# A change to a kernel

A Trainium2 kernel in raw Bass. Each change is traced through the code before it is run; then its result is given, and at the end why.

## The inputs

From the reference program:

~~~python
kernel_name = 'mk_conv_seq_d4_conv_nhwc256_r4_2fbc25'
~~~

The reference program's inputs, by name, type and shape:

~~~text
x: float32 [8, 16, 16, 64]
L0_conv_wq: float32 [64, 8]
L0_conv_bq: float32 [8]
L0_conv_wk: float32 [64, 8]
L0_conv_bk: float32 [8]
L0_conv_wv: float32 [64, 64]
L0_conv_bv: float32 [64]
L1_conv_gn_scale: float32 [64]
L1_conv_gn_bias: float32 [64]
L1_conv_Wq: float32 [64, 64]
L1_conv_bq: float32 [64]
L1_conv_Wk: float32 [64, 64]
L1_conv_bk: float32 [64]
L1_conv_Wv: float32 [64, 64]
L1_conv_bv: float32 [64]
L1_conv_Wo: float32 [64, 64]
L1_conv_bo: float32 [64]
L2_conv_in_proj_w: float32 [192, 64]
L2_conv_in_proj_b: float32 [192]
L2_conv_out_w: float32 [64, 64]
L2_conv_out_b: float32 [64]
L2_conv_w1: float32 [256, 64]
L2_conv_b1: float32 [256]
L2_conv_w2: float32 [64, 256]
L2_conv_b2: float32 [64]
L2_conv_g1: float32 [64]
L2_conv_beta1: float32 [64]
L2_conv_g2: float32 [64]
L2_conv_beta2: float32 [64]
L3_conv_w1: float32 [1, 1, 64, 128]
L3_conv_b1: float32 [128]
L3_conv_g1: float32 [128]
L3_conv_be1: float32 [128]
L3_conv_m1: float32 [128]
L3_conv_v1: float32 [128]
L3_conv_w2: float32 [3, 3, 4, 128]
L3_conv_b2: float32 [128]
L3_conv_g2: float32 [128]
L3_conv_be2: float32 [128]
L3_conv_m2: float32 [128]
L3_conv_v2: float32 [128]
L3_conv_w3: float32 [1, 1, 128, 64]
L3_conv_b3: float32 [64]
~~~

## The kernel

This version passes the check below. Parts that the changes do not touch are left out, as marked.

~~~python
from contextlib import ExitStack
import concourse.bass as bass
from concourse import mybir
F32 = mybir.dt.float32
F32R = mybir.dt.float32r
ALU = mybir.AluOpType
ACT = mybir.ActivationFunctionType
AX = mybir.AxisListType
IMAGES, SIDE, CH = 8, 16, 64
TOK = SIDE * SIDE
PAIRS = IMAGES // 2
GROUPS = PAIRS // 2
BLK = TOK // 128
RC = CH // 8
HEADS, HD = 8, 8
DFF = 256
FH = DFF // 128
CM = 128
PAD = SIDE + 2
HEX_RUNS = [[(-1, 0), (0, 0), (1, 0)], [(0, -1), (0, 1)], [(1, -1), (-1, 1)]]
NB = sum(len(run) for run in HEX_RUNS)
EPS_GN, EPS_LN, EPS_BN = 1e-6, 1e-5, 1e-3
# ... lines 23 to 27 left out
COL = {"L0_conv_bq": 0, "L0_conv_bk": 1}
# ... lines 29 to 32 left out
COLS = COL["L2_conv_b1"] + FH
STRIPS, CONV_BLOCKS = 4, CM // 32
PACKS = {
# ... lines 36 to 41 left out
def pack_width(pack):
    return sum(n for _, n in PACKS[pack])
def build(nc, t, out):
    ctx = ExitStack()
    with ctx:
        def sb(name, *shape):
            return ctx.enter_context(nc.sbuf_tensor(name, list(shape), F32))
        def sem(name):
            return ctx.enter_context(nc.semaphore(name))
        low = [ctx.enter_context(nc.psum_tensor(f"bank{i}", [128, 512], F32)) for i in range(6)]
        duo = ctx.enter_context(nc.psum_tensor("duo", [128, 1024], F32))
        bank = [b[:, :] for b in low] + [duo[:, 0:512], duo[:, 512:1024]]
        S_BANK = bank[0:3]
        T_BANK = bank[3:5]
        O_BANK = bank[5]
        W_BANK = bank[6:8]
        CAST_BANKS = [(bank[0], bank[1]), (bank[2], bank[3])]
        D_BANK = bank[4:6]
        head_cast = sb("head_cast", 128, 2 * PAIRS, 128)
        head_cast_r = ctx.enter_context(nc.sbuf_tensor("head_cast_r", [128, 2 * PAIRS, 128], F32R))
# ... lines 62 to 66 left out
        table = {}
# ... lines 68 to 72 left out
        vcol, ident, centre = table["vcol"], table["ident"], table["centre"]
# ... lines 74 to 78 left out
        outc = sb("outc", 128, 128)
        w2c = sb("w2c", 128, FH, CH)
        cb = sb("cb", 128, 3)
# ... lines 82 to 86 left out
        centre_r = ctx.enter_context(nc.sbuf_tensor("centre_r", [128, 2, 128], F32R))
# ... lines 88 to 120 left out
        att_hi = ctx.enter_context(nc.sbuf_tensor("att_hi", [128, 2, NB, 64], F32R))
        att_lo = ctx.enter_context(nc.sbuf_tensor("att_lo", [128, 2, NB, 64], F32R))
        avsum = sb("avsum", 128, 2, NB // 2, TOK)
        w1_hi = ctx.enter_context(nc.sbuf_tensor("w1_hi", [128, DFF], F32R))
        w1_lo = ctx.enter_context(nc.sbuf_tensor("w1_lo", [128, DFF], F32R))
        xs = ctx.enter_context(nc.sbuf_tensor("xs", [128, GROUPS, 2, 512], F32R))
# ... lines 127 to 133 left out
        strips = sb("strips", 128, 2, CONV_BLOCKS, 2, PAD, SIDE)
        products = [qkprod[:, 0, :, :], qkprod[:, 1, :, :]] + [
            ffh[:, i, :, :, :].rearrange("p a b c -> p (a b c)")[:, 0:NB * TOK]
            .rearrange("p (k n) -> p k n", k=NB) for i in range(2)]
        c2out = ffh[:, 0, :, :, :]
        fin = xT[:, :, :].rearrange("p (g j) n -> p g (j n)", g=GROUPS)
        x_in = [sem(f"x_in{j}") for j in range(PAIRS)]
        tables_in = {p: sem(f"{p}_in") for p in PACKS}
        stored = sem("stored")
        zeros_ready = sem("zeros_ready")
        zeroed = sem("zeroed")
        consts = sem("consts")
        eps_ready = sem("eps_ready")
        pool_step = sem("pool_step")
        dve_step = sem("dve_step")
        qb8_ready = sem("qb8_ready")
        prep_ps = sem("prep_ps")
        prep_sb = sem("prep_sb")
        qk0_ps, q0_sb = sem("qk0_ps"), sem("q0_sb")
        kz0_act, kz0_dve = sem("kz0_act"), sem("kz0_dve")
        v0_ps, v0_sb = sem("v0_ps"), sem("v0_sb")
        scores_ps = sem("scores_ps")
        max_ready = sem("max_ready")
        exp_done = sem("exp_done")
        norm_done = sem("norm_done")
        probT_ps, probT_sb = sem("probT_ps"), sem("probT_sb")
        pv_ps = sem("pv_ps")
        attn_out = sem("attn_out")
        stats_sb, gstats_ps, gstats_sb = sem("stats_sb"), sem("gstats_ps"), sem("gstats_sb")
        gvar_ready, grs_ready = sem("gvar_ready"), sem("grs_ready")
        h_ready = sem("h_ready")
        qkv1_ps, q1_sb, k1_sb, v1_sb = sem("qkv1_ps"), sem("q1_sb"), sem("k1_sb"), sem("v1_sb")
        kv2_border = sem("kv2_border")
        qkv2_ps, q2_sb, k2_sb, v2_sb = sem("qkv2_ps"), sem("q2_sb"), sem("k2_sb"), sem("v2_sb")
        prod_dve, prod_pool = sem("prod_dve"), sem("prod_pool")
        hexs_ps, cast_r = sem("hexs_ps"), sem("cast_r")
        hex_shift, hex_exp = sem("hex_shift"), sem("hex_exp")
        att_f32, att_upper, att_lower = sem("att_f32"), sem("att_upper"), sem("att_lower")
        cast_ps, avprod_sb, avsum_sb = sem("cast_ps"), sem("avprod_sb"), sem("avsum_sb")
# ... lines 173 to 177 left out
        w1_split, x_upper, x_lower = sem("w1_split"), sem("x_upper"), sem("x_lower")
# ... lines 179 to 182 left out
        c3_ps, fin_sb = sem("c3_ps"), sem("fin_sb")
        def col(name, k=0):
            r = COL[name] + k
            return vcol[:, r:r + 1]
        def hexview(buf, j, run, rows=SIDE, row0=0):
            (q0, r0), (q1_, r1_) = run[0], run[1]
            step = (r1_ - r0) * PAD + (q1_ - q0)
            base = buf[:, j, 1 + r0 + row0:1 + r0 + row0 + rows, 1 + q0:1 + q0 + SIDE]
            a = [list(x) for x in base.ap]
            return bass.AP(tensor=base.tensor, offset=base.offset,
                           ap=[a[0], [step, len(run)]] + a[1:])
        def rep(ap, n):
            a = [list(x) for x in ap.ap]
            return bass.AP(tensor=ap.tensor, offset=ap.offset, ap=[a[0], [0, n]] + a[1:])
        def key_product(engine, j, r):
            k0, n = RUN_START[r], len(HEX_RUNS[r])
            return engine.tensor_tensor(
                products[j][:, k0:k0 + n, :].rearrange("p k (a b) -> p k a b", b=SIDE),
                rep(q2[:, j, :].rearrange("p (a b) -> p a b", b=SIDE), n),
                hexview(k2, j, HEX_RUNS[r]), ALU.mult)
        block = ctx.enter_context(nc.Block())
        NATT = 2 * IMAGES
        SLOTS = NATT + 3
        QK2_SLOTS, V2_SLOTS = (13, 15, 17, 18), (14, 16, 17, 18)
        L0_BANKS = (bank[6], bank[7], bank[5])
        WARM_UP = 1
        PREPARE = 3
        OUT_BANK = [O_BANK] * (NATT // 2 - 1) + [T_BANK[0]]
        PROJ2 = [(bank[6], bank[7], bank[6])] * 2 + [(bank[1], bank[2], bank[0])] * 2
        POOL_RUNS = [(0, 2), (0, 2), (2,), (2,)]
        RUN_START = [0, 3, 5]
        UNITS = [(0, 0), (1, 0), (0, 1), (1, 1), (2, 0), (2, 1), (3, 0), (3, 1)]
        LAST_UNIT = [3, 4, 6, 8]
        AFFINE = [("L2_conv_g1", "L2_conv_beta1"), ("L2_conv_g2", "L2_conv_beta2")]
        def flat(ap):
            return ap.rearrange("p a b -> p (a b)")
        def shift(engine, c, r, s):
            d, f = (slice(1, SIDE), slice(0, SIDE - 1)) if s == 0 else (slice(0, SIDE - 1), slice(1, SIDE))
            return engine.tensor_copy(strips[32 * s:32 * s + 32, c % 2, r, :, 1:1 + SIDE, d],
                                      strips[32:64, c % 2, r, :, 1:1 + SIDE, f])
        @block.sync
        def _(sp):
            xd = t["xT"].rearrange("p (j n) -> p j n", j=PAIRS)
            for j in (0, 1):
                sp.dma_start(xT[:, j, :], xd[:, j, :]).then_inc(x_in[j], 16)
            for j in (2, 3):
                sp.dma_start(xT[:, j, :], xd[:, j, :]).then_inc(x_in[j], 16)
            sp.dma_start(packed["p2"][:, :], t["p2"]).then_inc(tables_in["p2"], 16)
            for gr in range(GROUPS):
                sp.wait_ge(fin_sb, gr + 1)
                sp.dma_start(out[:, 512 * gr:512 * gr + 512], fin[:, gr, :]).then_inc(stored, 16)
            sp.wait_ge(stored, 16 * GROUPS)
        @block.gpsimd
        def _(pool):
            g = nc.gpsimd
            g.memset(flat(kz0[:, :, :]), 0.0).then_inc(zeroed, 1)
            g.memset(flat(kz1[:, :, :]), 0.0).then_inc(zeroed, 1)
            g.memset(strips[:, :, :, :, :, :].rearrange("p a b c d e -> p (a b c d e)"), 0.0)\
                .then_inc(zeroed, 1)
            g.memset(flat(head_cast[:, :, :]), 0.0).then_inc(pool_step, 1)
            g.memset(minus_half[:, :], -0.5).then_inc(pool_step, 1)
            g.memset(epsln[:, :], EPS_LN).then_inc(pool_step, 1)
# ... lines 245 to 248 left out
            g.affine_select(out=v, in_=v, compare_op=ALU.not_equal, fill=1.0, base=0,
                            pattern=[[-16, 2 * PAIRS], [-1, 16], [0, HD]], channel_multiplier=1)\
                .then_inc(consts, 1)
            pool.wait_ge(tables_in["p0"], 16)
            pool.wait_ge(zeros_ready, 1)
            for buf, k in ((k2, 1), (v2, 2)):
                for h in range(GROUPS):
                    g.tensor_scalar(buf[:, 2 * h:2 * h + 2, :, :].rearrange("p a b c -> p (a b c)"),
                                    zeros[:, :], col("in_proj_b", k), None, ALU.add).then_inc(kv2_border, 1)
            pool.wait_ge(bn_ready, 1)
            g.tensor_tensor(bnr[:, :], bnv[:, :], minus_half[:, 0:2], ALU.pow).then_inc(bn_ready, 1)
# ... lines 260 to 269 left out
            for m, (j, c) in enumerate(UNITS):
# ... lines 271 to 273 left out
                total, terms = [b.rearrange("p k (h c n) -> p k h c n", h=2, c=2)[:, :, :, c, :]
                                for b in (avsum[:, j % 2, :, :], products[j])]
                g.tensor_tensor(total, terms[:, 0:NB - 1:2, :, :], terms[:, 1:NB - 1:2, :, :], ALU.add)\
                    .then_inc(avsum_sb, 1)
        @block.scalar
        def _(act):
            s = nc.scalar
            for p in ("p0", "p1"):
                act.dma_start(packed[p][:, :], t[p]).then_inc(tables_in[p], 16)
            s.preload_act_table_set("natural_log_exp_and_others")
            act.wait_ge(tables_in["p0"], 16)
            s.activation(qb8[:, :], col("L1_conv_bq"), ACT.Copy, scale=CH ** -0.5).then_inc(qb8_ready, 1)
            act.wait_ge(zeroed, 1)
            def queries0(gr):
                act.wait_ge(qk0_ps, gr + 1)
                qb = L0_BANKS[0]
                s.activation(q0[:, gr, :], qb[:, 0:TOK], ACT.Relu, bias=col("L0_conv_bq")).then_inc(q0_sb, 1)
            def keys0(gr):
                kb = L0_BANKS[1]
                for n in range(2):
                    h = slice(32 * n, 32 * n + 32)
                    s.activation(kz0[h, 4 * gr + n, :], kb[h, 0:TOK], ACT.Relu,
                                 bias=col("L0_conv_bk")[h]).then_inc(kz0_act, 1)
            queries0(0)
            keys0(0)
            def exps(n):
                act.wait_ge(max_ready, n + 1)
                if n >= 3:
                    act.wait_ge(norm_done, BLK * (n - 2))
                for b in range(BLK):
                    s.activation(prob[:, n % 3, b, :], S_BANK[n % 3][:, b * TOK:(b + 1) * TOK], ACT.Exp,
                                 bias=nmax[:, n, b:b + 1], accum_out=rsum[:, n, b:b + 1]).then_inc(exp_done, 1)
            def copy_probT(n):
                act.wait_ge(probT_ps, n + 1)
                if n >= 4:
                    act.wait_ge(pv_ps, n // 2 - 1)
                s.activation(flat(probT[:, n % 4, :, :]), T_BANK[n % 2], ACT.Copy).then_inc(probT_sb, 1)
            def keys_queries1(j):
                if j == 0:
                    act.wait_ge(qb8_ready, 1)
                    act.wait_ge(zeroed, 2)
                act.wait_ge(qkv1_ps, 3 * j + 1)
                s.activation(q1[:, j, :], W_BANK[0][:, 0:TOK], ACT.Identity, bias=qb8[:, :],
                             scale=CH ** -0.5).then_inc(q1_sb, 1)
                act.wait_ge(qkv1_ps, 3 * j + 2)
                for i in range(2):
                    h = slice(64 * i, 64 * i + 64)
                    s.activation(kz1[h, 2 * j + i, :], W_BANK[1][h, 0:TOK], ACT.Identity,
                                 bias=col("L1_conv_bk")[h]).then_inc(k1_sb, 1)
            def values1(j):
                act.wait_ge(qkv1_ps, 3 * j + 3)
                s.activation(flat(v1[:, 2 * j:2 * j + 2, :]), W_BANK[0][:, 0:TOK], ACT.Copy).then_inc(v1_sb, 1)
            def keys_queries2(j):
                act.wait_ge(kv2_border, 4)
                act.wait_ge(qkv2_ps, 3 * j + 1)
                s.activation(q2[:, j, :], PROJ2[j][0][:, 0:TOK], ACT.Identity, bias=col("in_proj_b", 0))\
                    .then_inc(q2_sb, 1)
                act.wait_ge(qkv2_ps, 3 * j + 2)
                s.activation(k2[:, j, 1:1 + SIDE, 1:1 + SIDE],
                             PROJ2[j][1][:, 0:TOK].rearrange("p (a b) -> p a b", b=SIDE),
                             ACT.Identity, bias=col("in_proj_b", 1)).then_inc(k2_sb, 1)
            def values2(j):
                act.wait_ge(qkv2_ps, 3 * j + 3)
                s.activation(v2[:, j, 1:1 + SIDE, 1:1 + SIDE],
                             PROJ2[j][2][:, 0:TOK].rearrange("p (a b) -> p a b", b=SIDE),
                             ACT.Identity, bias=col("in_proj_b", 2)).then_inc(v2_sb, 1)
            for n in range(SLOTS):
                if n in (7, 9, 11, 13):
                    values1((n - 7) // 2)
                if n < NATT:
                    exps(n)
                if n == 1:
# ... lines 346 to 348 left out
                if n in (6, 8, 10, 12):
                    keys_queries1(n // 2 - 3)
                if 2 <= n <= NATT:
                    copy_probT(n - 2)
                if n == NATT:
                    copy_probT(n - 1)
                if n in QK2_SLOTS:
                    keys_queries2(QK2_SLOTS.index(n))
                if n in V2_SLOTS:
                    values2(V2_SLOTS.index(n))
            act.wait_ge(tables_in["p1"], 16)
            for i in range(2):
                for half in range(2):
                    h = slice(64 * half, 64 * half + 64)
                    ins = s.activation(centre_r[h, i, :], centre[64 * i:64 * i + 64, :], ACT.Copy)
            ins.then_inc(stacked, 1)
            for c in range(2):
                act.wait_ge(hex_shift, c + 1)
                s.activation(flat(sexp[:, c, :, :]), flat(sexp[:, c, :, :]), ACT.Exp,
                             scale=float(HD) ** -0.5).then_inc(hex_exp, 1)
                act.wait_ge(att_f32, c + 1)
                s.activation(flat(att_hi[:, c, :, :]), flat(att[:, c, :, :]), ACT.Copy).then_inc(att_upper, 1)
            def squares(n):
                if n < 2:
                    act.wait_ge(av_used, 2 * n + 2)
                else:
                    act.wait_ge(d_ps, n - 1)
                    act.wait_ge(var_ps, n - 1)
                s.activation(sq[:, n % 2, :], D_BANK[n % 2], ACT.Square, bias=cb[:, n // 2:n // 2 + 1])\
                    .then_inc(sq_sb, 1)
            def inverse_std(n):
                act.wait_ge(var_ps, n + 1)
                s.activation(lnv[:, n % 2, :], bank[6], ACT.Ln, bias=epsln[:, :]).then_inc(lnv_sb, 1)
                act.wait_ge(lnv_sb, n + 1)
                if n >= 2:
                    act.wait_ge(xhat_sb, n - 1)
                s.activation(rstd[:, n % 2, :], lnv[:, n % 2, :], ACT.Exp, scale=-0.5).then_inc(rstd_sb, 1)
            def relu_ff(gr):
                for h in range(FH):
                    act.wait_ge(ff_ps, 2 * FH * gr + h + 1)
                    s.activation(ffh[:, gr, h, 0, :], bank[h], ACT.Relu,
                                 bias=col("L2_conv_b1", h)).then_inc(ff_act, 1)
            def conv1_out(c):
                act.wait_ge(c1_ps, c + 1)
                if c == 0:
                    act.wait_ge(bn_ready, 3)
                    act.wait_ge(zeroed, 3)
                if c >= 2:
                    act.wait_ge(c2_ps, c - 1)
                for r in range(CONV_BLOCKS):
                    h = slice(32 * r, 32 * r + 32)
                    s.activation(strips[32:64, c % 2, r, :, 1:1 + SIDE, :],
                                 bank[c][h, :].rearrange("p (j a b) -> p j a b", j=2, b=SIDE),
                                 ACT.Relu, bias=bnsh[h, 0:1]).then_inc(c1_sb, 1)
            def conv2_out(c):
                act.wait_ge(c2_ps, c + 1)
                s.activation(c2out[:, c // 2, c % 2, :], bank[7 - c % 2], ACT.Relu,
                             bias=bnsh[:, 1:2]).then_inc(c2_sb, 1)
            squares(0)
# ... lines 408 to 425 left out
        def _(dve):
            v = nc.vector
            step = [0]
            def done(ins):
                step[0] += 1
                ins.then_inc(dve_step, 1)
                dve.wait_ge(dve_step, step[0])
            v.memset(zeros[:, :], 0.0).then_inc(zeros_ready, 1)
            dve.wait_ge(tables_in["p0"], 16)
            dve.wait_ge(zeroed, 1)
            def keys0(gr):
                dve.wait_ge(qk0_ps, gr + 1)
                for n in range(2, 4):
                    h = slice(32 * n, 32 * n + 32)
                    v.tensor_scalar(kz0[h, 4 * gr + n, :], L0_BANKS[1][h, 0:TOK],
                                    col("L0_conv_bk")[h], 0.0, ALU.add, ALU.max).then_inc(kz0_dve, 1)
            def values0(gr):
                dve.wait_ge(v0_ps, gr + 1)
                v.tensor_copy(flat(v0[:, 4 * gr:4 * gr + 4, :]), L0_BANKS[2]).then_inc(v0_sb, 1)
            keys0(0)
            values0(0)
            def maxes(n):
                dve.wait_ge(scores_ps, n + 1)
                v.tensor_reduce(nmax[:, n, :], S_BANK[n % 3].rearrange("p (b m) -> p b m", b=BLK),
                                AX.X, ALU.max, negate=True).then_inc(max_ready, 1)
            def normalise(n):
                dve.wait_ge(exp_done, BLK * (n + 1))
                done(v.reciprocal(rrec[:, n, :], rsum[:, n, :]))
                if n >= 2:
                    dve.wait_ge(probT_ps, n - 1)
                for b in range(BLK):
                    v.tensor_scalar(probn[:, n % 2, b, :], prob[:, n % 3, b, :], rrec[:, n, b:b + 1], None,
                                    ALU.mult).then_inc(norm_done, 1)
            def residual(p):
                j = p % PAIRS
                dve.wait_ge(pv_ps, p + 1)
                bias, src, dst = (col("L0_conv_bv"), xT, yT) if p < PAIRS else (cb[:, 2:3], yT, zT)
                v.scalar_tensor_tensor(out=dst[:, j, :], in0=OUT_BANK[p][:, 0:TOK], scalar=bias, in1=src[:, j, :],
                                       op0=ALU.add, op1=ALU.add).then_inc(attn_out, 1)
            def stats(j):
                dve.wait_ge(attn_out, j + 1)
                done(v.bn_stats(bnst[:, j, :], yT[:, j, :]))
                v.bn_aggr(mv[:, j, :], bnst[:, j, :]).then_inc(stats_sb, 1)
            def group_variance(j):
                dve.wait_ge(gstats_ps, j + 1)
                dve.wait_ge(eps_ready, 1)
                v.tensor_tensor(gmv[:, j, :], O_BANK[:, 0:3], epsgn[:, :], ALU.add).then_inc(gstats_sb, 1)
                dve.wait_ge(gstats_sb, j + 1)
                v.scalar_tensor_tensor(out=gvar[:, j:j + 1], in0=gmv[:, j, 2:3], scalar=gmv[:, j, 2:3],
                                       in1=gmv[:, j, 1:2], op0=ALU.mult, op1=ALU.add).then_inc(gvar_ready, 1)
            def group_norm(j):
                dve.wait_ge(grs_ready, j + 1)
                done(v.tensor_scalar(gsc[:, j:j + 1], grs[:, j:j + 1], col("L1_conv_gn_scale"), None, ALU.mult))
                done(v.scalar_tensor_tensor(out=gbi[:, j:j + 1], in0=gmv[:, j, 0:1], scalar=gsc[:, j:j + 1],
                                            in1=col("L1_conv_gn_bias"), op0=ALU.mult, op1=ALU.subtract))
                v.tensor_scalar(hT[:, j, :], yT[:, j, :], gsc[:, j:j + 1], gbi[:, j:j + 1],
                                ALU.mult, ALU.subtract).then_inc(h_ready, 1)
            def prepared():
                dve.wait_ge(prep_ps, 1)
                v.tensor_copy(wvo1[:, :], W_BANK[0][:, 0:128])
                v.tensor_copy(outc[:, :], W_BANK[0][:, 128:256])
                v.tensor_copy(flat(w2c[:, :, :]), W_BANK[0][:, 256:384])
                v.tensor_copy(cb[:, 0:2], W_BANK[0][:, 384:386])
                v.tensor_tensor(cb[:, 2:3], W_BANK[0][:, 386:387], col("L1_conv_bo"), ALU.add)\
                    .then_inc(prep_sb, 1)
            def batch_norm_variances():
                for k, nm in enumerate(("L3_conv_v1", "L3_conv_v2")):
                    ins = v.tensor_scalar(bnv[:, k:k + 1], col(nm), EPS_BN, None, ALU.add)
                ins.then_inc(bn_ready, 1)
            def batch_norm():
                dve.wait_ge(bn_ready, 2)
                for k, (gm, b, mn, be) in enumerate((("L3_conv_g1", "L3_conv_b1", "L3_conv_m1", "L3_conv_be1"),
                                                     ("L3_conv_g2", "L3_conv_b2", "L3_conv_m2", "L3_conv_be2"))):
                    v.tensor_tensor(bnv[:, k:k + 1], col(b), col(mn), ALU.subtract)
                    done(v.tensor_tensor(bninv[:, k:k + 1], bnr[:, k:k + 1], col(gm), ALU.mult))
                    ins = v.scalar_tensor_tensor(out=bnsh[:, k:k + 1], in0=bnv[:, k:k + 1],
                                                 scalar=bninv[:, k:k + 1], in1=col(be),
                                                 op0=ALU.mult, op1=ALU.add)
                ins.then_inc(bn_ready, 1)
            def key_products(j):
                dve.wait_ge(q2_sb, j + 1)
                dve.wait_ge(k2_sb, j + 1)
                for r in range(len(HEX_RUNS)):
                    if r not in POOL_RUNS[j]:
                        ins = key_product(v, j, r)
                ins.then_inc(prod_dve, 1)
            for n in range(SLOTS):
                if n < NATT:
                    maxes(n)
                if n in (5, 7, 9, 11):
                    group_variance((n - 5) // 2)
                if n in (6, 8, 10, 12):
                    group_norm((n - 6) // 2)
                if 1 <= n <= NATT:
                    normalise(n - 1)
                if n == 2:
                    keys0(1)
                if n == 3:
                    values0(1)
                if 4 <= n <= NATT and n % 2 == 0:
                    residual((n - 4) // 2)
                if n == NATT:
                    residual(n // 2 - 1)
                if n in (4, 6, 8, 10):
                    stats((n - 4) // 2)
                if n in V2_SLOTS:
                    key_products(V2_SLOTS.index(n))
                if n == 2:
                    batch_norm_variances()
                if n == PREPARE + 1:
                    prepared()
                if n == 13:
                    batch_norm()
                if n == 4:
                    v.tensor_copy(w1_hi[:, :], table["w1T"]).then_inc(w1_split, 1)
                if n == SLOTS - 1:
                    dve.wait_ge(w1_split, 1)
                    v.tensor_tensor(w1_lo[:, :], table["w1T"], w1_hi[:, :].bitcast(F32), ALU.subtract)\
                        .then_inc(w1_split, 1)
                    v.tensor_copy(flat(head_cast_r[:, :, :]), flat(head_cast[:, :, :])).then_inc(cast_r, 1)
            dve.wait_ge(hexs_ps, GROUPS)
            sc = duo[:, 0:NB * 128].rearrange("p (k c n) -> p c k n", k=NB, c=2)
            def maxima(c):
                return v.tensor_reduce(smax[:, c, :], sc[:, c, :, :].rearrange("p k n -> p n k"), AX.X, ALU.max)
            def less_maxima(c):
                v.tensor_tensor(sexp[:, c, :, :], sc[:, c, :, :], rep(smax[:, c, :], NB),
                                ALU.subtract).then_inc(hex_shift, 1)
            def sums(c):
                dve.wait_ge(hex_exp, c + 1)
                done(v.tensor_reduce(ssum[:, c, :], sexp[:, c, :, :].rearrange("p k n -> p n k"), AX.X, ALU.add))
            def weights(c):
                done(v.reciprocal(ssum[:, c, :], ssum[:, c, :]))
                v.tensor_tensor(att[:, c, :, :], sexp[:, c, :, :], rep(ssum[:, c, :], NB), ALU.mult)\
                    .then_inc(att_f32, 1)
            def lower_halves(c):
                dve.wait_ge(att_upper, c + 1)
                v.tensor_tensor(att_lo[:, c, :, :], att[:, c, :, :], att_hi[:, c, :, :].bitcast(F32),
                                ALU.subtract).then_inc(att_lower, 1)
# ... lines 564 to 592 left out
            for i in range(2):
                v.tensor_tensor(c1s[:, i, :], c1[:, i, :], bank[7][:, 0:128], ALU.mult)
            v.tensor_tensor(ctaps[:, :, :, :], ctap,
                            rep(bank[7][:, 128:256], 3).rearrange("p t (r m) -> p r t m", m=32), ALU.mult)\
                .then_inc(taps_ready, 1)
            def layer_norm(n):
                gr = n % 2
                dst, (gain, shift) = (x1, x2)[n // 2], AFFINE[n // 2]
                dve.wait_ge(rstd_sb, n + 1)
                v.scalar_tensor_tensor(out=xhat[:, gr, :], in0=D_BANK[gr], scalar=cb[:, n // 2:n // 2 + 1],
                                       in1=rstd[:, gr, :], op0=ALU.add, op1=ALU.mult).then_inc(xhat_sb, 1)
                dve.wait_ge(xhat_sb, n + 1)
                v.tensor_scalar(dst[:, gr, :], xhat[:, gr, :], col(gain), col(shift), ALU.mult, ALU.add)\
                    .then_inc(ln_out, 1)
            def halves(gr):
                dve.wait_ge(ln_out, gr + 1)
                for i in range(2):
                    own = slice(64 * i, 64 * i + 64)
                    v.tensor_copy(xs[own, gr, i, :], x1[own, gr, :]).then_inc(x_upper, 1)
                for i in range(2):
                    own, other = slice(64 * i, 64 * i + 64), slice(64 - 64 * i, 128 - 64 * i)
                    dve.wait_ge(x_upper, 2 * gr + i + 1)
                    v.tensor_tensor(xs[other, gr, i, :], x1[own, gr, :], xs[own, gr, i, :].bitcast(F32),
                                    ALU.subtract).then_inc(x_lower, 1)
            def relu_ff(gr):
                for h in range(FH):
                    dve.wait_ge(ff_ps, 2 * FH * gr + FH + h + 1)
                    v.tensor_scalar(ffh[:, gr, h, 1, :], bank[FH + h], col("L2_conv_b1", h), 0.0,
                                    ALU.add, ALU.max).then_inc(ff_dve, 1)
            def shifts(c):
                if c >= 2:
                    dve.wait_ge(c2_ps, c - 1)
                for r in range(CONV_BLOCKS):
                    dve.wait_ge(c1_sb, CONV_BLOCKS * c + r + 1)
                    shift(v, c, r, 0)
                    shift(v, c, r, 2).then_inc(shifted, 1)
            def finish(gr):
                dve.wait_ge(c3_ps, gr + 1)
                v.tensor_scalar(fin[:, gr, :], D_BANK[gr], col("L3_conv_b3"), 0.0, ALU.add, ALU.max)\
                    .then_inc(fin_sb, 1)
# ... lines 633 to 647 left out
        def _(pe):
            mm = nc.tensor.matmul
            pe.wait_ge(zeros_ready, 1)
            for _ in range(WARM_UP):
                mm(bank[0], zeros[:, 0:128], zeros[:, 0:512], start=True, stop=True)
            pe.wait_ge(tables_in["p0"], 16)
            def project0(gr):
                if gr:
                    pe.wait_ge(q0_sb, 1)
                    pe.wait_ge(kz0_act, 2)
                    pe.wait_ge(kz0_dve, 2)
                for j in range(2):
                    pe.wait_ge(x_in[2 * gr + j], 16)
                    for n in range(2):
                        ins = mm(L0_BANKS[n][64 * j:64 * j + 64, 0:TOK],
                                 table["wqk0"][:, 64 * n:64 * n + 64], xT[:, 2 * gr + j, :],
                                 start=True, stop=True)
                ins.then_inc(qk0_ps, 1)
            def project0_values(gr):
                if gr:
                    pe.wait_ge(v0_sb, 1)
                for j in range(2):
                    for b in range(BLK):
                        ins = mm(L0_BANKS[2][:, (2 * j + b) * 128:(2 * j + b + 1) * 128],
                                 xT[:, 2 * gr + j, b * 128:b * 128 + 128], table["wv0_bd"],
                                 start=True, stop=True)
                ins.then_inc(v0_ps, 1)
            project0(0)
            project0_values(0)
            def scores(n):
                if n >= 3:
                    pe.wait_ge(exp_done, BLK * (n - 2))
                if n < IMAGES:
                    pe.wait_ge(q0_sb, n // 4 + 1)
                    pe.wait_ge(kz0_act, 2 * (n // 4 + 1))
                    pe.wait_ge(kz0_dve, 2 * (n // 4 + 1))
# ... lines 684 to 689 left out
                for b in range(BLK):
                    ins = mm(S_BANK[n % 3][:, b * TOK:(b + 1) * TOK], q[:, b * 128:b * 128 + 128], k,
                             start=True, stop=True)
                ins.then_inc(scores_ps, 1)
            def transposes(n):
                pe.wait_ge(norm_done, BLK * (n + 1))
                if n >= 2:
                    pe.wait_ge(probT_sb, n - 1)
                for mb in range(BLK):
                    for b in range(BLK):
                        ins = nc.tensor.transpose(T_BANK[n % 2][:, mb * TOK + b * 128:mb * TOK + b * 128 + 128],
                                                  probn[:, n % 2, b, mb * 128:mb * 128 + 128], ident)
                ins.then_inc(probT_ps, 1)
            def attend(p):
                j = p % PAIRS
                pe.wait_ge(probT_sb, 2 * p + 2)
                if p == 0:
                    pe.wait_ge(v0_sb, 2)
                if 0 < p < NATT // 2 - 1:
                    pe.wait_ge(attn_out, p)
                if 0 < p <= PAIRS:
                    pe.wait_ge(gstats_sb, p)
                if p < PAIRS:
                    val = v0
                else:
                    pe.wait_ge(v1_sb, j + 1)
                    val = v1
                for mb in range(BLK):
                    for i in range(2):
                        ins = mm(OUT_BANK[p][64 * i:64 * i + 64, 0:TOK], val[:, 2 * j + mb, 64 * i:64 * i + 64],
                                 probT[:, (2 * p + i) % 4, mb, :], start=mb == 0, stop=mb == BLK - 1)
                ins.then_inc(pv_ps, 1)
            def prepare():
                pe.wait_ge(tables_in["p1"], 16)
                pe.wait_ge(tables_in["p2"], 16)
                pe.wait_ge(q0_sb, 2)
                b = W_BANK[0]
                mm(b[:, 0:128], table["wv1T_bd"], table["wo1_bd"], start=True, stop=True)
                mm(b[:, 128:256], table["outw_bd"], centre, start=True, stop=True)
                for h in range(FH):
                    mm(b[:, 256 + h * CH:256 + h * CH + CH], table["w2"][:, h * 128:h * 128 + 128],
                       centre[:, 0:CH], start=True, stop=True)
                for k, name in enumerate(("L2_conv_out_b", "L2_conv_b2")):
                    mm(b[:, 384 + k:385 + k], centre, col(name), start=True, stop=True)
                mm(b[:, 386:387], table["wo1_bd"], col("L1_conv_bv"), start=True, stop=True).then_inc(prep_ps, 1)
            def group_stats(j):
                pe.wait_ge(stats_sb, j + 1)
                mm(O_BANK[:, 0:2], table["pairavg"], mv[:, j, :], start=True, stop=True)
                mm(O_BANK[:, 2:3], table["pairdiff"], mv[:, j, 0:1], start=True, stop=True)\
                    .then_inc(gstats_ps, 1)
            def project1(j):
                pe.wait_ge(h_ready, j + 1)
                if j == 0:
                    pe.wait_ge(prep_sb, 1)
                    pe.wait_ge(kz0_act, 4)
                    pe.wait_ge(kz0_dve, 4)
                else:
                    pe.wait_ge(v1_sb, j)
                mm(W_BANK[0][:, 0:TOK], table["wq1_bd"], hT[:, j, :], start=True, stop=True).then_inc(qkv1_ps, 1)
                if j:
                    pe.wait_ge(k1_sb, 2 * j)
                mm(W_BANK[1][:, 0:TOK], table["wk1_bd"], hT[:, j, :], start=True, stop=True).then_inc(qkv1_ps, 1)
            def project1_values(j):
                pe.wait_ge(q1_sb, j + 1)
                for b in range(BLK):
                    ins = mm(W_BANK[0][:, b * 128:b * 128 + 128],
                             hT[:, j, b * 128:b * 128 + 128], wvo1[:, :], start=True, stop=True)
                ins.then_inc(qkv1_ps, 1)
            def project2(j, k):
                if k == 0:
                    pe.wait_ge(attn_out, PAIRS + j + 1)
                    if j == 0:
                        pe.wait_ge(v1_sb, PAIRS)
                        pe.wait_ge(k1_sb, 2 * PAIRS)
                    if j == 2:
                        pe.wait_ge(exp_done, BLK * NATT)
                    if j == 1:
                        pe.wait_ge(v2_sb, 1)
                    if j == 3:
                        pe.wait_ge(q2_sb, 3)
                if k == 1 and j % 2:
                    pe.wait_ge(k2_sb, j)
                if k == 2 and j < 2:
                    pe.wait_ge(q2_sb, j + 1)
                if k == 2 and j == 3:
                    pe.wait_ge(v2_sb, 3)
                mm(PROJ2[j][k][:, 0:TOK], inT[:, k, :], zT[:, j, :], start=True, stop=True).then_inc(qkv2_ps, 1)
            def head_sums(gr):
                if gr == 0:
                    pe.wait_ge(v2_sb, 2)
                    pe.wait_ge(k2_sb, 2)
# ... lines 781 to 789 left out
                ins.then_inc(hexs_ps, 1)
            for n in range(SLOTS):
                if n < NATT:
                    scores(n)
                if n == 2:
# ... lines 795 to 799 left out
                if n in (7, 9, 11, 13):
                    project1_values((n - 7) // 2)
                if 2 <= n <= NATT:
                    transposes(n - 2)
                if n == NATT:
                    transposes(n - 1)
                if n == PREPARE:
                    prepare()
                if 4 <= n <= NATT and n % 2 == 0:
                    attend((n - 4) // 2)
                if n == NATT:
                    attend(n // 2 - 1)
                if n in (6, 8, 10, 12):
                    project1((n - 6) // 2)
                if n in QK2_SLOTS:
                    project2(QK2_SLOTS.index(n), 0)
                    project2(QK2_SLOTS.index(n), 1)
                if n == V2_SLOTS[-1]:
                    head_sums(0)
                if n in V2_SLOTS:
                    project2(V2_SLOTS.index(n), 2)
            head_sums(1)
            def cast(m):
                j, c = UNITS[m]
                if m == 0:
                    pe.wait_ge(cast_r, 1)
                    pe.wait_ge(k2_sb, PAIRS)
                    pe.wait_ge(v2_sb, PAIRS)
                    pe.wait_ge(probT_sb, NATT)
                if m >= 2:
                    pe.wait_ge(avprod_sb, m - 1)
                if m in (0, 2):
                    pe.wait_ge(att_lower, c + 1)
                for h in range(2):
                    w = head_cast_r[:, 4 * h + 2 * (j % 2) + j // 2, :]
                    for a in (att_hi, att_lo):
                        ins = mm(CAST_BANKS[m % 2][h][:, 0:NB * 64], w, flat(a[:, c, :, :]),
                                 start=a is att_hi, stop=a is att_lo)
                ins.then_inc(cast_ps, 1)
            def centre_input(gr):
                pe.wait_ge(attn_out, 2 * PAIRS)
                pe.wait_ge(probT_sb, NATT)
                mm(D_BANK[gr], centre, zT[:, 2 * gr:2 * gr + 2, :].rearrange("p a b -> p (a b)"),
                   start=True, stop=False)
            def out_single(j):
                o = D_BANK[j // 2][:, TOK * (j % 2):TOK * (j % 2) + TOK]
                pe.wait_ge(avprod_sb, LAST_UNIT[j])
                mm(o, outc[:, :], products[j][:, NB - 1, :], start=False, stop=False)
            def out_sums(j):
                o = D_BANK[j // 2][:, TOK * (j % 2):TOK * (j % 2) + TOK]
                pe.wait_ge(avsum_sb, LAST_UNIT[j])
                for k in range(NB // 2):
                    ins = mm(o, outc[:, :], avsum[:, j % 2, k, :], start=False,
                             stop=j % 2 == 1 and k == NB // 2 - 1)
                ins.then_inc(av_used, 1)
            def batch_norm_rows():
                pe.wait_ge(bn_ready, 3)
                pe.wait_ge(hex_shift, 2)
                for k in range(2):
                    b = bninv[:, k:k + 1]
                    column = bass.AP(tensor=b.tensor, offset=b.offset, ap=[list(b.ap[0]), [0, 128]])
                    ins = mm(bank[7][:, 128 * k:128 * k + 128], column, ident, start=True, stop=True)
                ins.then_inc(bnrow_ps, 1)
            def variance(n):
                pe.wait_ge(sq_sb, n + 1)
                if n:
                    pe.wait_ge(lnv_sb, n)
                mm(bank[6], table["mean64"], sq[:, n % 2, :], start=True, stop=True).then_inc(var_ps, 1)
            def feed_forward1(gr):
                pe.wait_ge(w1_split, 2)
                pe.wait_ge(stacked, 1)
                for i in range(2):
                    pe.wait_ge(x_lower, 2 * gr + i + 1)
                    for h in range(FH):
                        if gr:
                            pe.wait_ge(ff_act if i == 0 else ff_dve, h + 1)
                        for w in (w1_hi, w1_lo):
                            ins = mm(bank[FH * i + h], w[:, 128 * h:128 * h + 128], xs[:, gr, i, :],
                                     start=w is w1_hi, stop=w is w1_lo)
                        ins.then_inc(ff_ps, 1)
            def feed_forward2(gr):
                for i in range(2):
                    mm(D_BANK[gr], centre_r[:, i, :], xs[:, gr, i, :], start=i == 0, stop=False)
                for h in range(FH):
                    pe.wait_ge(ff_act, 2 * gr + h + 1)
                    pe.wait_ge(ff_dve, 2 * gr + h + 1)
                    for i in range(2):
                        ins = mm(D_BANK[gr][64 * i:64 * i + 64, :], w2c[:, h, :], ffh[:, gr, h, i, :],
                                 start=False, stop=h == FH - 1)
                ins.then_inc(d_ps, 1)
            def conv1(c):
                gr, i = c // 2, c % 2
                pe.wait_ge(ln_out, 3 + gr)
                if c == 0:
                    pe.wait_ge(taps_ready, 1)
                    pe.wait_ge(ff_act, 4)
                    pe.wait_ge(ff_dve, 4)
                mm(bank[c], c1s[:, i, :], x2[:, gr, :], start=True, stop=True).then_inc(c1_ps, 1)
            def conv2(c):
                pe.wait_ge(shifted, CONV_BLOCKS * (c + 1))
                if c == 1:
                    pe.wait_ge(lnv_sb, 4)
                if c >= 2:
                    pe.wait_ge(c2_sb, c - 1)
                for ty in range(3):
                    for r in range(CONV_BLOCKS):
                        ins = mm(bank[7 - c % 2][32 * r:32 * r + 32, :], ctaps[:, r, ty, :],
                                 strips[:, c % 2, r, :, ty:ty + SIDE, :], start=ty == 0, stop=ty == 2)
                ins.then_inc(c2_ps, 1)
            def residual(gr):
                pe.wait_ge(ln_out, 3 + gr)
                mm(D_BANK[gr], ident, x2[:, gr, :], start=True, stop=False)
            def conv3(gr):
                for i in range(2):
                    pe.wait_ge(c2_sb, 2 * gr + i + 1)
                    ins = mm(D_BANK[gr][64 * i:64 * i + 64, :], table["c3"], c2out[:, gr, i, :],
                             start=False, stop=True)
                ins.then_inc(c3_ps, 1)
            centre_input(0)
            pe.wait_ge(hex_exp, 1)
            centre_input(1)
            cast(0)
            cast(1)
            batch_norm_rows()
            cast(2)
            cast(3)
            cast(4)
            out_single(0)
            cast(5)
            out_sums(0)
            cast(6)
            cast(7)
            out_single(1)
            out_sums(1)
            out_single(2)
            out_single(3)
            variance(0)
            out_sums(2)
            out_sums(3)
            variance(1)
            feed_forward1(0)
            feed_forward2(0)
# ... lines 942 to 957 left out
_OUT = "out_dram"
def packed_inputs(inputs):
# ... lines 960 to 962 left out
    def diagonal(name, w):
        part[name][0:64, 0:64] = w
        part[name][64:128, 64:128] = w
# ... lines 966 to 975 left out
    for k in range(3):
        b = f["L2_conv_in_proj_b"][CH * k:CH * k + CH]
        part["vcol"][:, COL["in_proj_b"] + k] = np.concatenate([b, b])
    for h in range(FH):
# ... lines 980 to 982 left out
    diagonal("wk1_bd", f["L1_conv_Wk"])
    diagonal("wv1T_bd", f["L1_conv_Wv"].T)
    diagonal("wo1_bd", f["L1_conv_Wo"])
    diagonal("outw_bd", f["L2_conv_out_w"])
    for k in range(3):
        w = f["L2_conv_in_proj_w"][CH * k:CH * k + CH].T
        for i in range(2):
            part["inT_bd"][64 * i:64 * i + 64, 128 * k + 64 * i:128 * k + 64 * i + 64] = w
# ... lines 991 to 1014 left out
def kernel(**inputs):
# ... lines 1016 to 1020 left out
    aps = {name: nc.dram_tensor(f"in_{name}", a.shape, F32, kind="ExternalInput").ap()
           for name, a in arrays.items()}
    out = nc.dram_tensor(_OUT, (128, PAIRS * TOK), F32, kind="ExternalOutput").ap()
# ... lines 1024 to 1028 left out
~~~

## The check

Each version is built for the chip and then run in the instruction-level simulator with its race detector on. The run must end, and the outputs must be finite and agree with the reference within bounds. A version can fail by a data race, a semaphore race, a deadlock, NaN or inf, wrong values, a read of memory that it has not written, or a refusal by the build. The simulator fills memory that was never written with NaN and refuses most reads of bytes that still belong to an earlier tile.

## Change 1, to the kernel above

~~~diff
--- before.py
+++ after.py
@@ -149,6 +149,7 @@
         qb8_ready = sem("qb8_ready")
         prep_ps = sem("prep_ps")
         prep_sb = sem("prep_sb")
+        prep2_ps, prep2_sb = sem("prep2_ps"), sem("prep2_sb")
         qk0_ps, q0_sb = sem("qk0_ps"), sem("q0_sb")
         kz0_act, kz0_dve = sem("kz0_act"), sem("kz0_dve")
         v0_ps, v0_sb = sem("v0_ps"), sem("v0_sb")
@@ -205,6 +206,7 @@
         SLOTS = NATT + 3
         QK2_SLOTS, V2_SLOTS = (13, 15, 17, 18), (14, 16, 17, 18)
         L0_BANKS = (bank[6], bank[7], bank[5])
+        PREP_BANK = bank[3]
         WARM_UP = 1
         PREPARE = 3
         OUT_BANK = [O_BANK] * (NATT // 2 - 1) + [T_BANK[0]]
@@ -366,6 +368,11 @@
                 act.wait_ge(hex_shift, c + 1)
                 s.activation(flat(sexp[:, c, :, :]), flat(sexp[:, c, :, :]), ACT.Exp,
                              scale=float(HD) ** -0.5).then_inc(hex_exp, 1)
+                if c == 0:
+                    act.wait_ge(prep2_ps, 1)
+                    s.activation(outc[:, :], PREP_BANK[:, 0:128], ACT.Copy)
+                    s.activation(flat(w2c[:, :, :]), PREP_BANK[:, 128:256], ACT.Copy)
+                    s.activation(cb[:, 0:2], PREP_BANK[:, 256:258], ACT.Copy).then_inc(prep2_sb, 1)
                 act.wait_ge(att_f32, c + 1)
                 s.activation(flat(att_hi[:, c, :, :]), flat(att[:, c, :, :]), ACT.Copy).then_inc(att_upper, 1)
             def squares(n):
@@ -483,10 +490,7 @@
             def prepared():
                 dve.wait_ge(prep_ps, 1)
                 v.tensor_copy(wvo1[:, :], W_BANK[0][:, 0:128])
-                v.tensor_copy(outc[:, :], W_BANK[0][:, 128:256])
-                v.tensor_copy(flat(w2c[:, :, :]), W_BANK[0][:, 256:384])
-                v.tensor_copy(cb[:, 0:2], W_BANK[0][:, 384:386])
-                v.tensor_tensor(cb[:, 2:3], W_BANK[0][:, 386:387], col("L1_conv_bo"), ALU.add)\
+                v.tensor_tensor(cb[:, 2:3], W_BANK[0][:, 128:129], col("L1_conv_bo"), ALU.add)\
                     .then_inc(prep_sb, 1)
             def batch_norm_variances():
                 for k, nm in enumerate(("L3_conv_v1", "L3_conv_v2")):
@@ -721,17 +725,22 @@
                 ins.then_inc(pv_ps, 1)
             def prepare():
                 pe.wait_ge(tables_in["p1"], 16)
+                pe.wait_ge(q0_sb, 2)
+                mm(W_BANK[0][:, 0:128], table["wv1T_bd"], table["wo1_bd"], start=True, stop=True)
+                mm(W_BANK[0][:, 128:129], table["wo1_bd"], col("L1_conv_bv"), start=True, stop=True)\
+                    .then_inc(prep_ps, 1)
+            def prepare2():
                 pe.wait_ge(tables_in["p2"], 16)
-                pe.wait_ge(q0_sb, 2)
-                b = W_BANK[0]
-                mm(b[:, 0:128], table["wv1T_bd"], table["wo1_bd"], start=True, stop=True)
-                mm(b[:, 128:256], table["outw_bd"], centre, start=True, stop=True)
+                pe.wait_ge(probT_sb, NATT)
+                pe.wait_ge(attn_out, 2 * PAIRS)
+                b = PREP_BANK
+                mm(b[:, 0:128], table["outw_bd"], centre, start=True, stop=True)
                 for h in range(FH):
-                    mm(b[:, 256 + h * CH:256 + h * CH + CH], table["w2"][:, h * 128:h * 128 + 128],
+                    mm(b[:, 128 + h * CH:128 + h * CH + CH], table["w2"][:, h * 128:h * 128 + 128],
                        centre[:, 0:CH], start=True, stop=True)
                 for k, name in enumerate(("L2_conv_out_b", "L2_conv_b2")):
-                    mm(b[:, 384 + k:385 + k], centre, col(name), start=True, stop=True)
-                mm(b[:, 386:387], table["wo1_bd"], col("L1_conv_bv"), start=True, stop=True).then_inc(prep_ps, 1)
+                    ins = mm(b[:, 256 + k:257 + k], centre, col(name), start=True, stop=True)
+                ins.then_inc(prep2_ps, 1)
             def group_stats(j):
                 pe.wait_ge(stats_sb, j + 1)
                 mm(O_BANK[:, 0:2], table["pairavg"], mv[:, j, :], start=True, stop=True)
@@ -828,6 +837,8 @@
                     pe.wait_ge(probT_sb, NATT)
                 if m >= 2:
                     pe.wait_ge(avprod_sb, m - 1)
+                if m == 1:
+                    pe.wait_ge(prep2_sb, 1)
                 if m in (0, 2):
                     pe.wait_ge(att_lower, c + 1)
                 for h in range(2):
@@ -916,11 +927,11 @@
                              start=False, stop=True)
                 ins.then_inc(c3_ps, 1)
             centre_input(0)
-            pe.wait_ge(hex_exp, 1)
             centre_input(1)
+            prepare2()
+            batch_norm_rows()
             cast(0)
             cast(1)
-            batch_norm_rows()
             cast(2)
             cast(3)
             cast(4)
~~~

### Trace

1. The diff, in its order.
 - Semaphores `prep2_ps` and `prep2_sb` are added.
 - `PREP_BANK = bank[3]`, which is also `T_BANK[0]`, `OUT_BANK[7]` and `CAST_BANKS[1][1]`.
 - ACT, at c == 0, waits `prep2_ps` 1 and copies PREP_BANK columns 0:128, 128:256 and 256:258 into `outc`, `w2c` and `cb[:, 0:2]`; the last copy increments `prep2_sb`.
 - DVE `prepared()` keeps only `wvo1` and `cb[:, 2:3]`; its bias column moves from 386 to 128.
 - PE `prepare()` keeps the p1 and `q0_sb` waits and two matmuls, and loses the p2 wait.
 - PE `prepare2()` is new: waits p2, `probT_sb` 16 and `attn_out` 8, then five matmuls.
 - `cast(1)` gains a wait on `prep2_sb` 1.
 - The tail loses `pe.wait_ge(hex_exp, 1)`, and `batch_norm_rows()` moves before `cast(0)`.

2. Columns in PREP_BANK. `outw_bd` x `centre` fills 0:128. The h loop fills 128:192 and 192:256 (CH = 64). The k loop fills 256 and 257. ACT reads exactly 0:258, so nothing unwritten is read, and 258 fp32 fit one bank of 512. In W_BANK[0], 0:128 and 128:129 are written and read back. Each matmul is a complete start/stop group on its own columns, so a later clear of the written-bits loses no partial sum.

3. Who held bank[3] before `prepare2`? The transposes of even n, read by `copy_probT`: 16 increments of `probT_sb`, and the wait is for NATT = 16. `attend(7)` writes T_BANK[0] and DVE `residual(7)` reads it. The count of `attn_out` is 4 for p < 4 and 4 more for p = 4..7, so 8 = 2 * PAIRS covers that read. PROJ2 uses banks 6, 7, 1, 2 and 0. The `head_sums` writes are left out; their printed reader is `sc`, over `duo`. No overlap on bank[3] is visible.

4. Who writes bank[3] next? CAST_BANKS[1] = (bank[2], bank[3]), first in cast(1). Its `pe.wait_ge(prep2_sb, 1)` follows the third ACT copy; ACT is strict FIFO, so the two earlier reads have also finished. `cast(0)` uses banks 0 and 1 and may overlap the copies, in different banks. That closes the bank conflict.

5. Consumers of the moved results. `outc` is read from `out_single(0)` on, after cast(1) on PE; `w2c` in `feed_forward2`, later still. `squares(0)` reads `cb[:, 0:1]` on ACT, the engine that wrote it. Is a same-engine wait missing? It waits `av_used` 2, incremented by PE after PE passed `prep2_sb` 1, so the write is complete. DVE `layer_norm` reads cb after `rstd_sb`, which descends from that. `cb[:, 2:3]` is still written by DVE, on different bytes; `residual(4)` waits `pv_ps` 5, and PE passed `prep_sb` in `project1(0)`.

6. Removed `hex_exp` wait: was it protecting bank[5]? `centre_input(1)` writes D_BANK[1] = bank[5] = O_BANK. Its readers are `residual` of p < 7 and `group_variance`. `attn_out` 8 is awaited inside `centre_input`, and the DVE group reads precede those in DVE order, with `gstats_sb` 1..4 awaited in attend(1..4). Nothing depends on `hex_exp` here.

7. `batch_norm_rows` earlier. It writes bank[7] columns 0:256, which lie in `duo`. Its own `hex_shift` 2 wait covers both readers of `sc`. Can it hang? `hex_shift` 2 comes from DVE `less_maxima(1)`, and the order of the calls on DVE is left out (lines 564 to 592). Only a DVE wait on `cast_ps` before that call would close a cycle, and none is printed. ACT at c = 0 waits `prep2_ps`, which PE gives before `batch_norm_rows`; `prepare2` needs only the p2 load and slot-loop results. No cycle appears in the printed lines.

8. The removed p2 wait. What else did it order? Before, `prepare()` at PE slot 3 held `tables_in["p1"]` and `tables_in["p2"]`, and every later PE read and every waiter on `prep_ps` inherited both. In the printed lines, p2 is awaited nowhere else before the change. Now its only printed wait is in `prepare2`, after slot 18.

9. PE reads between slot 3 and `prepare2` include `pairavg` and `pairdiff` in `group_stats`, `wq1_bd` and `wk1_bd` in `project1` (slots 6, 8, 10, 12), and `inT[:, k, :]` in `project2` (slots 13 to 18). `project2(0, 0)` waits `attn_out` 5, `v1_sb` 4 and `k1_sb` 8. None of these carries p2 any more, since `x_in`, p0 and p1 are separate semaphores.

10. DVE at n == 4: `prepared()` waits `prep_ps` 1, then `v.tensor_copy(w1_hi[:, :], table["w1T"])` is issued with no table wait of its own. Printed DVE waits name p0 only. Before, `prep_ps` brought both p1 and p2; now it brings p1 alone. If `w1T` is in p2, nothing orders the sync queue's DMA write of `packed["p2"]` against this read.

11. Which pack holds which table? The PACKS entries are left out (lines 36 to 41). The printed evidence: the diff carries the p2 wait along with `outw_bd` and `w2`, layer-2 tables, while `wv1T_bd` and `wo1_bd`, layer 1, stay under p1. ACT awaits p1 for `centre`. If packs follow first use, then `inT_bd` and `w1T`, also layer 2, sit beside `outw_bd` in p2. This is an inference, not a printed fact.

12. Could the DMA's place in the queue order it? p2 follows the four x loads on sync, and x is awaited through `x_in`. The Trainium skill, under DMA: Bandwidth & Descriptors, says two DMAs through one engine are not ordered and only the full completion semaphore shows landing; `x_in` of earlier loads says nothing of p2. Late arrival in time is no ordering either, and the race detector looks for the missing edge. The q0/q1 chain adds none.

13. New operands: ACT reads PSUM fp32 and writes SBUF fp32, legal; matmul outputs lie within one bank. Two more semaphores stay below the 256 on the core, of which some are reserved.

14. Weighing. The riskiest new accesses by bank, ACT reads of bank[3], are closed by `prep2_sb`. The open fault is the lost transitive wait on p2: first at the DVE copy of `w1T` at slot 4, then at `inT` in `project2`. It would hold on every schedule if either table is in p2, which the layer grouping makes likely but the printed lines do not prove. A hang through the hidden DVE order ranks well below. The forecast is a data race between the p2 load and its early readers.

Verdict before the run: it fails with a data race (chance of passing: 35 in 100).

### Result

The version failed with a data race.

~~~text
RaceCondition: Single-core race (core 0)
READ(p2) without proper synchronization with prior op WRITE(p2) that updates p2_in to 16, but this READ only waited on p2_in >= 0. The prior op is SDMA packets on HWDGE queue of SP (qSPDynamicHW) engines 0,1,2,3,4,5,6,7,8,9,10,11,12,13,14,15 (#4 on engine 0).
Prior Instruction I-56 :  SP DMACopy out=[dt.float32@p2_set:[[1904, 128], [1, 1904]]] in=[dt.float32@in_p2_set:[[1904, 128], [1, 1904]]] queue=qSPDynamicHW mode=Copy oob_is_err=True cce_op=AluOpType.bypass single_packet=False ant_dge_precooked=True  update:S[p2_in]+=16
Current Instruction I-446 : DVE TensorCopy out=[dt.float32r@w1_hi_set:[[256, 128], [1, 256]]] in=[dt.float32@p2_set+512:[[1904, 128], [1, 256]]]  update:S[w1_split]++1
~~~

## Trying a fix

Step 10 found this: I-446 is the DVE copy of `w1T` into `w1_hi`, with `p2_in` >= 0; I-56 is the SP load raising it by 16. DVE needs its own p2 wait; PE gets one in `group_stats(0)`, ahead of the reads step 9 lists.

~~~diff
--- before.py
+++ after.py
@@ -542,4 +542,5 @@
                     batch_norm()
                 if n == 4:
+                    dve.wait_ge(tables_in["p2"], 16)
                     v.tensor_copy(w1_hi[:, :], table["w1T"]).then_inc(w1_split, 1)
                 if n == SLOTS - 1:
@@ -743,4 +744,6 @@
                 ins.then_inc(prep2_ps, 1)
             def group_stats(j):
+                if j == 0:
+                    pe.wait_ge(tables_in["p2"], 16)
                 pe.wait_ge(stats_sb, j + 1)
                 mm(O_BANK[:, 0:2], table["pairavg"], mv[:, j, :], start=True, stop=True)
~~~

DVE now waits for all 16 increments before `w1T`, and PE does so before `pairavg`, `project1` and `project2`, so every printed early reader is ordered after the load. The SP load needs no engine, so neither wait can close a cycle. The remaining risk is a second fault in the change: a hidden DVE order behind the earlier `batch_norm_rows`, or a left-out reader that inherited p2. Both rank well below a pass. Chance of passing: 84 in 100.

The patched version passed the check.

The run confirms that the version passes with both waits; it was not run on a chip. The DVE wait cures the reported read. The PE wait guesses at the left-out packs, and no run tested it alone: after the DVE wait, `h_ready` already brings p2 to `project1` and `project2`, so it matters only if `pairavg` or `pairdiff` is in p2. DVE and PE lose part of the deferral; the `w1T` copy with its wait could move to the last slot, but then `h_ready` would no longer bring p2, and the PE wait would also be needed for any table of `project1` or `project2` that is in p2.

## Why change 1 failed

A DMA's data has landed only once the full increment of 16 has arrived, as the Trainium skill's DMA page says, and in this kernel a reader of p2 on any engine needs a path from that count. Before the change `prep_ps` gave DVE that path: PE had waited for p2 before the matmul that raises it.

A chip could read old bytes into `w1_hi`. Nothing guarantees that the load has landed by slot 4.

The trace in hindsight. The forecast was right. Step 10 decided it: "now it brings p1 alone". Step 8 prepared it by asking what else the moved wait ordered.

Step 6 has one false statement: "Its readers are `residual` of p < 7 and `group_variance`". DVE `values0` also reads bank[5], as `L0_BANKS[2]`. That read is closed by `pe.wait_ge(v0_sb, 2)` in `attend(0)`, so the conclusion holds.

Step 4 also has a false statement: `cast(0)` "may overlap the copies". `cast(0)` waits `att_lower` 1, which DVE `lower_halves(0)` gives only after `att_upper` 1, and ACT gives that after the three copies in its own order. So `cast(0)` already follows the copies; the conclusion that there is no bank conflict holds.

Step 11 guessed the pack contents, since PACKS is left out; the message confirms `w1T` in p2. For `inT` in step 9 the runs show nothing either way, and p2 stays likely. Step 7 has a false statement: "Only a DVE wait on `cast_ps`" before `less_maxima(1)` would close a cycle. A wait there on `bnrow_ps`, or on any other count that PE gives only after its `hex_shift` wait, would close one too. The step rested on the hidden DVE order; the patched version keeps that PE order, so no hang arises there in the simulator.

To carry over. When a semaphore wait for a DMA load is moved later on one engine, list every reader on all engines that inherited it, through program order on that engine or through another semaphore, and check that each still has a path from the full increment of 16.
